# A change to a kernel

A Trainium2 kernel in raw Bass. Each change is traced through the code before it is run; then its result is given, and at the end why.

## The inputs

From the reference program:

~~~python
kernel_name = 'mk_sandwich_d1_jaxref_r4_cadaa4'
_drawn_inputs = setup_inputs
def setup_inputs(seed: int=0):
    np.random.seed(seed)
    _w = jnp.asarray
    def _L0_attn_setup():
        import math
        import jax, jax.numpy as jnp
        import numpy as np
        D_MODEL = 512
        NUM_HEADS = 16
        D_HEAD = D_MODEL // NUM_HEADS
        THETA = 10000.0
        def _rope_tables(seq_len, d_head):
            idx = jnp.arange(0, d_head, 2, dtype=jnp.float32)
            inv_freq = THETA ** (-idx / d_head)
            angles = jnp.arange(seq_len, dtype=jnp.float32)[:, None] * inv_freq[None, :]
            return (jnp.cos(angles), jnp.sin(angles))
        def _apply_rope(x, cos, sin):
            B, H, S, d = x.shape
            xp = x.reshape(B, H, S, d // 2, 2)
            xe, xo = (xp[..., 0], xp[..., 1])
            rot = jnp.stack([xe * cos - xo * sin, xe * sin + xo * cos], axis=-1)
            return rot.reshape(B, H, S, d)
        key = jax.random.key(seed)
        k_x, k_q, k_k, k_v, k_o = jax.random.split(key, 5)
        std = math.sqrt(2.0 / (D_MODEL + D_MODEL))
        x = jax.random.normal(k_x, (4, 512, D_MODEL), dtype=jnp.float32)
        Wq = jax.random.normal(k_q, (D_MODEL, D_MODEL), dtype=jnp.float32) * std
        Wk = jax.random.normal(k_k, (D_MODEL, D_MODEL), dtype=jnp.float32) * std
        Wv = jax.random.normal(k_v, (D_MODEL, D_MODEL), dtype=jnp.float32) * std
        Wo = jax.random.normal(k_o, (D_MODEL, D_MODEL), dtype=jnp.float32) * std
        return {'x': x, 'Wq': Wq, 'Wk': Wk, 'Wv': Wv, 'Wo': Wo}
    _L0_attn_in = _L0_attn_setup()
    def _L0_ffn_setup():
        import jax, jax.numpy as jnp
        import numpy as np
        E = 64
        K = 8
        D = 512
        F = 128
        FS = 128
        key = jax.random.key(seed)
        ks = jax.random.split(key, 9)
        s = 0.02
        return {'x': jax.random.normal(ks[0], (2, 256, D), jnp.float32), 'router_w': jax.random.normal(ks[1], (E, D), jnp.float32) * s, 'Wg': jax.random.normal(ks[2], (E, F, D), jnp.float32) * s, 'Wu': jax.random.normal(ks[3], (E, F, D), jnp.float32) * s, 'Wd': jax.random.normal(ks[4], (E, D, F), jnp.float32) * s, 'Wsg': jax.random.normal(ks[5], (FS, D), jnp.float32) * s, 'Wsu': jax.random.normal(ks[6], (FS, D), jnp.float32) * s, 'Wsd': jax.random.normal(ks[7], (D, FS), jnp.float32) * s, 'Wse': jax.random.normal(ks[8], (1, D), jnp.float32) * s}
    _L0_ffn_in = _L0_ffn_setup()
    _d = {'L0_attn_x': _L0_attn_in['x'], 'L0_attn_Wq': _L0_attn_in['Wq'], 'L0_attn_Wk': _L0_attn_in['Wk'], 'L0_attn_Wv': _L0_attn_in['Wv'], 'L0_attn_Wo': _L0_attn_in['Wo'], 'L0_ffn_router_w': _L0_ffn_in['router_w'], 'L0_ffn_Wg': _L0_ffn_in['Wg'], 'L0_ffn_Wu': _L0_ffn_in['Wu'], 'L0_ffn_Wd': _L0_ffn_in['Wd'], 'L0_ffn_Wsg': _L0_ffn_in['Wsg'], 'L0_ffn_Wsu': _L0_ffn_in['Wsu'], 'L0_ffn_Wsd': _L0_ffn_in['Wsd'], 'L0_ffn_Wse': _L0_ffn_in['Wse']}
    _x0 = _d['L0_attn_x']
    _d['L0_attn_x'] = jax.random.normal(jax.random.fold_in(jax.random.key(seed), 1), (4, 512, 512), dtype=_x0.dtype)
    del _x0
    return _d
def setup_inputs(seed=0):
    import zlib
    import numpy as np
    out = dict(_drawn_inputs(seed))
    spreads = {}
    factors = {}
    for name, (base, spread) in spreads.items():
        noise = np.random.default_rng([zlib.crc32(name.encode()), seed]).standard_normal(out[name].shape)
        drawn = base * np.exp(spread * noise) if base else spread * noise
        out[name] = jnp.asarray(drawn.astype(out[name].dtype))
    for name, factor in factors.items():
        out[name] = (out[name] * factor).astype(out[name].dtype)
    return out
~~~

## The kernel

This version passes the check below. Parts that the changes do not touch are left out, as marked.

~~~python
from contextlib import ExitStack
import numpy as np
import concourse.bass as bass
from concourse import mybir
FP32 = mybir.dt.float32
FP16 = mybir.dt.float16
INT32 = mybir.dt.int32
ACT = mybir.ActivationFunctionType
ALU = mybir.AluOpType
AX = mybir.AxisListType
P = 128
B, S, D = 4, 512, 512
H, DH = 16, 32
E, K, F = 64, 8, 128
THETA = 10000.0
EPS = 1e-5
TB = S // P
TILES = B * TB
DC = D // P
HG = P // DH
G = H // HG
QKV = 3 * P
GATEUP = 2 * F
MASKED = -1.0e38
SCALE = float(DH) ** -0.5
WCOLS = DC * GATEUP + D
NW = 8
XROW = D + E
HIGH = (B * S * K + E * (P - 1)) // P + 1
RING = 16
STEPPED = tuple(m for m in range(B * S // P * K) if m % 2 == 1)
# ... lines 32 to 37 stand in the diff
LEAD_QKT = 2
ON_ACT = 3
FIRST_STEPS = [("xt", 0), ("xt", 1), ("proj", 0), ("xt", 2), ("proj", 1), ("xt", 3), ("proj", 2), ("qkt", 0),
               ("proj", 3), ("qkt", 1)]
NOWHERE = TABLES * B * S
SUM_ON_PE = tuple(i for i in range(TILES) if i not in (0, 3, 5, 8, 10, 13, 15))
NORM_X_AT = (BLOCKS - 6, BLOCKS - 5, BLOCKS - 3, BLOCKS - 2)
def sandwich_kernel(nc, x, wqkv, wo, router, experts, rope, mask, ident, before, ones, upto, below,
                    steps, count, token, out):
    ctx = ExitStack()
    with ctx:
        def sb(name, shape, dtype=FP32):
            return ctx.enter_context(nc.sbuf_tensor(name, shape, dtype))
        def sem(name):
            return ctx.enter_context(nc.semaphore(name))
        x_sb = sb("x_sb", [P, TILES, D])
        attn_t = sb("attn_t", [P, TILES, G, P])
        x2_t = sb("x2_t", [P, DC, B * S])
# ... lines 56 to 59 left out
        ident_sb = sb("ident_sb", [P, P])
        before_sb = sb("before_sb", [P, P])
        ones_sb = sb("ones_sb", [P, P])
# ... lines 63 to 66 left out
        count_h = sb("count_h", [P, HIGH], FP16)
        token_sb = sb("token_sb", [P, TILES])
# ... lines 69 to 74 left out
        rt = sb("rt", [P, 5, TILES])
        slot_i = sb("slot_i", [P, TILES, K], INT32)
        part_i = sb("part_i", [P, 2, TILES, K], INT32)
        low_1 = sb("low_1", [P, RING, P], FP16)
# ... lines 79 to 81 left out
        pairs_i = sb("pairs_i", [1, 2], INT32)
# ... lines 83 to 85 left out
        token_i = sb("token_i", [P, COLS], INT32)
        idx = sb("idx", [P, DEEP, 2], INT32)
# ... lines 88 to 101 left out
        rows_t = work[:, 1152:2176].rearrange("p (a c n) -> p a c n", a=2, c=DC)
        gate = work[:, 3200:3456].rearrange("p (a n) -> p a n", a=2)
        hidden = work[:, 3456:3712].rearrange("p (a n) -> p a n", a=2)
        hidden_t = work[:, 3712:3968].rearrange("p (a n) -> p a n", a=2)
        up_s = work[:, 2176:2432].rearrange("p (a n) -> p a n", a=2)
        qkv_all = sb("qkv_all", [P, 2 * TB * QKV])
# ... lines 108 to 118 stand in the diff
        n_rep = qkv_all[0:E, 2496:2496 + P]
        past_end = qkv_all[0:E, 2624:2624 + HIGH]
        prob_e = wo_sb[:, 0:2, :].rearrange("p a n -> p (a n)").rearrange("p (t e) -> p t e", e=E)
        slots = wo_sb[:, 2:4, :].rearrange("p a n -> p (a n)").rearrange("p (t e) -> p t e", e=E)
        unchosen = work[:, 384:512].rearrange("p (a e) -> p a e", a=2)
        top_e = work[:, 512:512 + TILES * K].rearrange("p (t k) -> p t k", k=K)
# ... lines 125 to 132 stand in the diff
            big[:, 0:batch_sums], big[:, batch_sums:2 * batch_sums],
            x2_t[:, :, :].rearrange("p c n -> p (c n)")[:, 0:batch_sums],
            y_shared.rearrange("p t n -> p (t n)")[:, 0:batch_sums])]
# ... lines 136 to 139 left out
        x2_rows = nc.dram_tensor("x2_rows", (B * S, XROW), FP32).ap()
        all_sums = nc.dram_tensor("sum_rows", (TABLES * B * S, D), FP32).ap()
        sum_rows = [all_sums[p * B * S:(p + 1) * B * S, :] for p in range(TABLES)]
        all_sums_v = all_sums.rearrange("(s t p) d -> p t s d", s=TABLES, p=P)
        ps = ctx.enter_context(nc.psum_tensor("ps", [P, 8, 512], FP32))
# ... lines 145 to 183 left out
        s_own = sem("s_own")
# ... lines 185 to 193 left out
        s_x2t = sem("s_x2t")
# ... lines 195 to 200 left out
        s_sigmoid = sem("s_sigmoid")
# ... lines 202 to 212 left out
        s_row_ps = sem("s_row_ps")
        s_tables = sem("s_tables")
        s_high = sem("s_high")
# ... lines 216 to 226 stand in the diff
        s_sy = sem("s_sy")
        s_ready = sem("s_ready")
        s_idx = sem("s_idx")
# ... lines 230 to 239 left out
        s_y = sem("s_y")
# ... lines 241 to 244 left out
        s_lnd = sem("s_lnd")
        s_norm = sem("s_norm")
        s_fin = sem("s_fin")
# ... lines 248 to 253 stand in the diff
        s_scatter = [sem(f"s_scatter{p}") for p in range(TABLES)]
        s_sums = [sem(f"s_sums{i}") for i in range(TILES)]
        def sum_bank(i):
# ... lines 257 to 260 left out
        sums_v = [r.rearrange("(t p) d -> p t d", p=P) for r in sum_rows]
        x2_v = x2_rows.rearrange("(t p) d -> p t d", p=P)
        LOADS = [(ident_sb[:, :], ident), (rope_sb[:, :, :], rope),
                 (mask_sb[:, :], mask), (wo_sb[:, :, :], wo), (router_sb[:, :, :], router),
                 (before_sb[:, :], before), (ones_sb[:, :], ones), (upto_sb[:, :], upto), (below_sb[:, :], below),
# ... lines 266 to 273 left out
        def _(sp):
# ... lines 275 to 281 left out
            for b in range(1, B):
                sp.dma_start(x_sb[:, b * TB:(b + 1) * TB, :], x_v[:, b * TB:(b + 1) * TB, :]).then_inc(s_xin[b], 16)
            sp.dma_start(*LOADS[I_MASK]).then_inc(s_in[I_MASK], 16)
            sp.dma_start(wqkv_sb[:, :, 1, :], wqkv[:, :, 1, :]).then_inc(s_wqkv1, 16)
            sp.dma_start(wqkv_sb[:, :, 2:G, :], wqkv[:, :, 2:G, :]).then_inc(s_in[I_WQKV], 16)
            for i in range(I_WO, len(LOADS)):
                sp.dma_start(*LOADS[i]).then_inc(s_in[i], 16)
            sp.wait_ge(s_attn, ATT)
            for r in range(NW - 1):
                sp.dma_start(w_ring[:, r, :], experts[r]).then_inc(s_wl[r], 16)
            sp.dma_start(w_ring[:, NW - 1, :], experts[E]).then_inc(s_ws, 16)
            for i in range(TILES):
                sp.wait_ge(s_x2, i + 1)
                sp.dma_start(x2_v[:, i, 0:D], xn[:, i % 2, :]).then_inc(s_x2d[i % 2], 16)
# ... lines 296 to 306 stand in the diff
                    end = sp.value_load(ends_i[0:1, bass.ts(j * NW + r, 1)], min_val=1, max_val=HIGH)
                    sp.wait_ge(s_dn, end)
                    sp.dma_start(w_ring[:, r, :], experts[j * NW + (r + NW)]).then_inc(s_wl[r], 16)
                    if r >= 2:
                        sp.wait_ge(s_wl[r - 2], (j + 2) * 16)
                        sp.sem_inc(s_ready, 1)
                for r in range(NW - 2, NW):
                    sp.wait_ge(s_wl[r], (j + 2) * 16)
                    sp.sem_inc(s_ready, 1)
            sp.wait_ge(s_routed, 1)
            for i in range(TILES):
                sp.dma_start(sums_of(i), all_sums_v[:, i, :, :]).then_inc(s_sums[i], 16)
# ... lines 319 to 323 left out
        def _(pool):
# ... lines 325 to 361 left out
            for i in range(TILES + 4):
                if i < TILES:
                    pool.wait_ge(s_stat, i + 1)
                    pool.tensor_tensor(out=x_sb[:, i, :], in0=x_sb[:, i, :], in1=delta[:, i % 2, :],
                                       op=ALU.add).then_inc(s_x1, 1)
                if i == 0:
                    pool.memset(earlier[:, 0, :], 0.0).then_inc(s_first, 1)
                if i >= 4:
                    k = i - 4
                    pool.wait_ge(s_chosen, k + 1)
                    if k == 0:
                        pool.wait_ge(s_first, 1)
                    else:
# ... lines 375 to 405 stand in the diff
            last_sum = pool.to_reg(TABLES * B * S - 1)
# ... lines 407 to 431 stand in the diff
                scatter(c)
            with pool.Fori(0, full) as j:
                for c in range(DEEP):
# ... lines 435 to 437 left out
            pool.wait_ge(s_y, full * DEEP + (DEEP + 1))
            pool.wait_ge(s_scatter[0], (full * 2 + 4) * 16)
            pool.sem_inc(s_issue, 1)
            scatter(0)
            for q in range(DEEP):
                pool.wait_ge(s_gather[q], (full + (2 if q < 3 else 1)) * 16)
                pool.sem_inc(s_issue, 1)
# ... lines 445 to 453 left out
        def _(act):
# ... lines 455 to 511 left out
            for i in range(TILES + 3):
# ... lines 513 to 531 left out
                if 1 <= i <= TILES:
# ... lines 533 to 537 left out
                    act.activation(xn[:, r % 2, :], x_sb[:, r, :], ACT.Identity, bias=small[:, r % 4, 7:8],
                                   scale=small[:, r % 4, 6:7]).then_inc(s_x2, 1)
            act.wait_ge(s_log, TILES)
            act.activation(rt[:, 4, :], logits[:, :, E], ACT.Exp, scale=-1.0).then_inc(s_e2, 1)
# ... lines 542 to 545 left out
            def steps_of(n):
                for m in range(n * K, (n + 1) * K):
                    if m in STEPPED:
                        if m >= RING:
# ... lines 550 to 578 stand in the diff
                act.wait_ge(s_xg_ps, t + 1)
                act.activation(rows_t[:, p, :, :], ps[:, p, :].rearrange("p (c n) -> p c n", c=DC),
                               ACT.Copy).then_inc(s_xg, 1)
# ... lines 582 to 591 stand in the diff
                    silu(t, (c + 1) % 2)
                    turned(t + 2, (c + 1) % 2)
            act.preload_act_table(ACT.Sqrt)
            for i in range(TILES + 1):
# ... lines 596 to 598 left out
                if i >= 1:
# ... lines 600 to 602 left out
                    act.activation(sums_of(k)[:, 0, :], total, ACT.Identity, bias=moments[:, k, 0:1],
                                   scale=rstd[:, k:k + 1]).then_inc(s_norm, 1)
        @block.tensor
        def _(pe):
            def xt(b4, t, bank):
# ... lines 608 to 610 left out
                for c in range(DC):
                    mm = pe.transpose(bank[:, bass.ts(c, P)], xn[:, t % 2, bass.ts(c, P)], ident_sb[:, :])
                mm.then_inc(s_xt_ps, 1)
            def proj(n, g, t, bank, after_xt=None):
# ... lines 615 to 618 left out
                for c in range(DC):
                    mm = pe.matmul(bank[:, 0:QKV], x_t[:, c, bass.ts(t, P)], wqkv_sb[:, c, g % G, :],
                                   start=(c == 0), stop=(c == DC - 1))
                mm.then_inc(s_qkv_ps, 1)
            def qkt(n, t, k):
# ... lines 624 to 630 left out
                for c in range(2):
                    mm = pe.transpose(turn_bank[:, bass.ts(c, P)], roped[:, t % 2, bass.ts(c, P)], ident_sb[:, :])
# ... lines 633 to 714 left out
            def project(i):
                if i >= 2:
                    pe.wait_ge(s_stat, i - 1)
                for g in range(G):
                    mm = pe.matmul(ps[:, i % 2, :], attn_t[:, i, g, :], wo_sb[:, g, :], start=(g == 0), stop=(g == G - 1))
                mm.then_inc(s_y_ps, 1)
            def turn_x2(i):
                pe.wait_ge(s_x2, i + 1)
                if i >= 2:
                    pe.wait_ge(s_x2t, i - 1)
                for c in range(DC):
                    mm = pe.transpose(ps[:, 2 + i % 2, bass.ts(c, P)], xn[:, i % 2, bass.ts(c, P)], ident_sb[:, :])
                mm.then_inc(s_x2t_ps, 1)
            def route(i):
                pe.wait_ge(s_x2t, i + 1)
                if i >= 2:
                    pe.wait_ge(s_log, i - 1)
                for c in range(DC):
# ... lines 733 to 757 stand in the diff
                    pe.wait_ge(s_log, TILES)
                pe.transpose(ps[:, 4, 0:P], hidden[:, i % 2, :], ident_sb[:, :]).then_inc(s_sht, 1)
            def shared_down(i):
                pe.wait_ge(s_shte, i + 1)
                if i >= 1:
                    pe.wait_ge(s_sy, i)
                pe.matmul(ps[:, 5, :], hidden_t[:, i % 2, :], w_ring[:, NW - 1, DC * GATEUP:WCOLS],
                          start=True, stop=True).then_inc(s_sdn, 1)
            tables = ps[:, 7, :]
            def spread_rows(half):
                o = ps[:, half, :]
                pe.wait_ge(s_in[I_BEFORE], 16)
                pe.wait_ge(s_in[I_ONES], 16)
                pe.wait_ge(s_stat, TILES)
                pe.wait_ge(s_prefix, 8 * half + 8)
                mine = chosen[:, 8 * half:8 * half + 8, :].rearrange("p t e -> p (t e)")
                ahead = earlier[:, 8 * half:8 * half + 8, :].rearrange("p t e -> p (t e)")
                pe.matmul(o, before_sb[:, :], mine, start=True, stop=False)
                pe.matmul(o, ones_sb[:, :], ahead, start=False, stop=False)
            def count_rows():
                pe.wait_ge(s_prefix, TILES)
                pe.matmul(tables[0:E, 0:1], earlier[:, TILES, :], ones_sb[:, 0:1], start=True, stop=True).then_inc(s_cnt_ps, 1)
            def place_rows():
                for i in (I_UPTO, I_BELOW):
                    pe.wait_ge(s_in[i], 16)
                pe.wait_ge(s_cnt, 1)
                pe.matmul(tables[0:E, 8:9], upto_sb[:, :], n_col[:, 1:2], start=True, stop=True)
                pe.matmul(tables[0:1, 16:16 + E], n_col[:, 1:2], upto_sb[:, :], start=True, stop=True).then_inc(s_ends_ps, 1)
                for half in range(2):
                    below_8 = below_sb[:, :].rearrange("f (o e) -> f o e", o=1).broadcast_to([E, 8, E])
# ... lines 788 to 794 stand in the diff
                    if m in STEPPED:
                        pe.wait_ge(s_step, STEPPED.index(m) + 1)
                        mm = pe.matmul(ps[:, 7, 0:HIGH + 1], low_1[:, m % RING, :], high_1[:, m % RING, :],
                                       start=(m == STEPPED[0]), stop=(m == STEPPED[-1]))
                    else:
# ... lines 800 to 830 stand in the diff
                pe.load(slots_at, ring_i[0:1, bass.ts(j, 1), :].rearrange("o j k -> o (j k)"))
            def slot_of(k):
                return pe.snap(slots_at[k], min_val=0, max_val=NW - 1)
            def up(t, p, slot):
                pe.wait_ge(s_xg, t + 1)
                for c in range(DC):
                    mm = pe.matmul(ps[:, 2 + p, 0:GATEUP], rows_t[:, p, c, :], w_ring[:, slot, c * GATEUP:(c + 1) * GATEUP],
                                   start=(c == 0), stop=(c == DC - 1))
                mm.then_inc(s_gu, 1)
            def turn_hidden(t, p):
                pe.wait_ge(s_hid, t + 1)
                pe.transpose(ps[:, 4, 0:P], hidden[:, p, :], ident_sb[:, :]).then_inc(s_ht_ps, 1)
            def down(t, p, slot):
# ... lines 844 to 859 stand in the diff
                    down(t - 1, c % 2, slot_of(c))
                    turn_rows(t + 2, (c + 3) % DEEP, (j + (1 + (c + 3) // DEEP)) * 16)
                    turn_hidden(t, (c + 1) % 2)
                    up(t + 1, c % 2, slot_of(c + 2))
                load_slots(j + 1)
            down(quads * DEEP, 0, slot_of(0))
            for n, i in enumerate(SUM_ON_PE):
# ... lines 867 to 869 left out
                for p in range(TABLES):
                    mm = pe.matmul(sum_bank(i), ident_sb[:, :], sums_of(i)[:, p, :], start=(p == 0), stop=(p == TABLES - 1))
                mm.then_inc(s_sum_ps, 1)
        @block.vector
        def _(dve):
# ... lines 875 to 970 left out
            def step(ins):
                own[0] += 1
                ins.then_inc(s_own, 1)
                dve.wait_ge(s_own, own[0])
# ... lines 975 to 1035 left out
            dve.reciprocal(rt[:, 3, :], rt[:, 3, :]).then_inc(s_share, 1)
            dve.wait_ge(s_ends_ps, 1)
            dve.tensor_copy(n_col[:, 2:3], ps[0:E, 7, 8:9]).then_inc(s_own, 1)
            dve.tensor_scalar(ends_i[:, :], ps[0:1, 7, 16:16 + E], 1.0, None, ALU.add).then_inc(s_tables, 1)
            own[0] += 1
            bodies = rt[0:1, 0, 0:1]
            step(dve.tensor_scalar(bodies, ps[0:1, 7, 15 + E:16 + E], (DEEP - 3) / 2, 1.0 / DEEP, ALU.add, ALU.mult))
            step(dve.tensor_scalar(bodies, bodies, 8388608.0, None, ALU.add))
            dve.tensor_scalar(past_end, count_sb[0:E, 0:HIGH], n_col[:, 2:3], None, ALU.is_ge).then_inc(s_cnt, 1)
            dve.tensor_scalar(pairs_i[:, 0:1], bodies, -8388609.0, None, ALU.add).then_inc(s_own, 1)
            own[0] += 1
            dve.tensor_scalar(pairs_i[:, 1:2], bodies, -8388608.0, None, ALU.add).then_inc(s_tables, 1)
# ... lines 1048 to 1062 stand in the diff
            dve.tensor_scalar(part_i[:, 1], slot_i[:, :, :], 7, None, ALU.logical_shift_right).then_inc(s_own, 1)
            own[0] += 2
# ... lines 1065 to 1072 stand in the diff
            step(dve.tensor_scalar(col_i[:, 0:HIGH], tile_expert, float(E - 1), None, ALU.min))
            dve.tensor_scalar(weights_i[:, 0:HIGH], tile_expert, float(E - 1), 1.0, ALU.min, ALU.add).then_inc(s_tables, 1)
            by_body = col_i[:, :].rearrange("o (j k) -> o j k", k=DEEP)
            step(dve.tensor_scalar(ring_i[:, :, 0:DEEP], by_body, NW - 1, None, ALU.bitwise_and))
            dve.tensor_scalar(ring_i[:, 0:COLS // DEEP - 1, DEEP:DEEP + 2], by_body[:, 1:, 0:2], NW - 1, None,
# ... lines 1078 to 1107 stand in the diff
                return dve.value_load(col_i[0:1, bass.ts(t, 1)], min_val=0, max_val=E - 1)
# ... lines 1109 to 1115 stand in the diff
                dve.wait_ge(s_weight, t + 1)
                dve.scalar_tensor_tensor(out=hidden[:, p, :], in0=gate[:, p, :], scalar=wcol[:, p:p + 1],
                                         in1=ps[:, 2 + p, F:GATEUP], op0=ALU.mult, op1=ALU.mult).then_inc(s_hid, 1)
            def take_y(t, q, r):
# ... lines 1120 to 1139 stand in the diff
                    hide(t, (c + 1) % 2)
                    take_y(t - 1, c, (j * 2 + (c // TABLES + 1)) * 16)
                    take_hidden(t, (c + 1) % 2)
                    q = (c + 2) % DEEP
                    weight(t + 1, q, (j + (1 + (c + 2) // DEEP)) * 16)
                    stage_gather(t + (DEEP + 1), q)
            take_y(quads * DEEP, 0, (quads * 2 + 1) * 16)
# ... lines 1147 to 1170 left out
def _constants():
    idx = np.arange(0, DH, 2, dtype=np.float32)
# ... lines 1173 to 1181 left out
    tables = {
        "rope": rope, "mask": mask, "ident": np.eye(P),
        "before": p[:, None] < p[None, :],
        "ones": np.ones((P, P)),
        "upto": e[:, None] <= e[None, :],
        "below": P * (e[:, None] < e[None, :]),
# ... lines 1188 to 1220 left out
~~~

## The check

Each version is built for the chip and then run in the instruction-level simulator with its race detector on. The run must end, and the outputs must be finite and agree with the reference within bounds. A version can fail by a data race, a semaphore race, a deadlock, NaN or inf, wrong values, a read of memory that it has not written, or a refusal by the build. The simulator fills memory that was never written with NaN and refuses most reads of bytes that still belong to an earlier tile.

## Change 1, to the kernel above

~~~diff
--- before.py
+++ after.py
@@ -32,6 +32,11 @@
 DEEP = 6
 TABLES = 3
 COLS = HIGH + 2 * DEEP
+LATE = 3
+EARLY = TILES - LATE
+HEAD = DEEP + 2
+FILL_A = {3: 0, 4: 1, 5: 3, 6: 4, 7: 6, 8: 8, 9: 9, 10: 11, 11: 12, 12: 14}
+FILL_B = {4: 2, 6: 5, 7: 7, 9: 10, 11: 13, 12: 15}
 BLOCKS = G * TB
 ATT = B * BLOCKS
 LEAD_PROJ = 4
@@ -108,11 +113,11 @@
         qkv = qkv_all[:, :].rearrange("p (a t n) -> p a t n", a=2, t=TB)
         chosen = qkv_all[:, 0:1024].rearrange("p (t e) -> p t e", e=E)
         earlier = qkv_all[:, 1024:2048 + E].rearrange("p (t e) -> p t e", e=E)
-        table_f = qkv_all[:, 2112:2112 + HIGH]
-        table_z = qkv_all[:, 2112 + HIGH:2112 + 2 * HIGH]
-        high_1 = qkv_all[:, 0:RING * (HIGH + 1) // 2].bitcast(FP16).rearrange("p (a n) -> p a n", a=RING)
-        stepped_f = qkv_all[:, 2496:2496 + HIGH + 1]
-        step_d = qkv_all[:, 2752:2752 + HIGH]
+        table_f = qkv_all[:, 0:HIGH]
+        table_z = qkv_all[:, HIGH:2 * HIGH]
+        high_1 = qkv_all[:, 1024:1024 + RING * (HIGH + 1) // 2].bitcast(FP16).rearrange("p (a n) -> p a n", a=RING)
+        stepped_f = qkv_all[:, 384:384 + HIGH + 1]
+        step_d = qkv_all[:, 640:640 + HIGH]
         step_at = work[:, 640:640 + TILES * K].rearrange("p (t k) -> p t k", k=K)
         slot_f = work[:, 0:P].rearrange("p (t k) -> p t k", k=K)
         part_f = work[:, P:3 * P].rearrange("p (a t k) -> p a t k", a=2, k=K)
@@ -125,8 +130,9 @@
         probs_t = x2_t[:, 0:2, :].rearrange("p c n -> p (c n)").rearrange("p (a h k n) -> p a h k n", a=2, h=HG, k=TB)
         zeros = x2_t[:, 2:4, :]
         x2_flat = x2_t[:, :, :].rearrange("p c n -> p (c n)")
-        rows = x2_flat[:, 0:DEEP * XROW].rearrange("p (a n) -> p a n", a=DEEP)
-        y_sb = x2_flat[:, DEEP * XROW:DEEP * (XROW + D)].rearrange("p (a n) -> p a n", a=DEEP)
+        rows = [x2_t[:, q // 2, q % 2 * XROW:(q % 2 + 1) * XROW] for q in range(DEEP)]
+        y_sb = [x2_t[:, DC - 1, q * D:(q + 1) * D] for q in range(DC - 1)] + \
+            [x2_t[:, c, (DC - 1) * D:DC * D] for c in range(DEEP - DC + 1)]
         y_shared = attn_t[:, :, :, :].rearrange("p t g n -> p t (g n)")
         batch_sums = TABLES * TB * D
         sums = [a.rearrange("p (t s n) -> p t s n", s=TABLES, t=TB) for a in (
@@ -216,11 +222,13 @@
         s_step_at = sem("s_step_at")
         s_step = sem("s_step")
         s_one_used = sem("s_one_used")
+        s_head = sem("s_head")
         s_table = sem("s_table")
         s_sgu = sem("s_sgu")
         s_silu = sem("s_silu")
         s_up = sem("s_up")
         s_shid = sem("s_shid")
+        s_late = sem("s_late")
         s_sht = sem("s_sht")
         s_shte = sem("s_shte")
         s_sdn = sem("s_sdn")
@@ -248,6 +256,7 @@
         s_out = sem("s_out")
         s_x2d = [sem(f"s_x2d{p}") for p in range(2)]
         s_combd = sem("s_combd")
+        s_ysh = sem("s_ysh")
         s_wl = [sem(f"s_wl{r}") for r in range(NW)]
         s_ws = sem("s_ws")
         s_gather = [sem(f"s_gather{q}") for q in range(DEEP)]
@@ -296,11 +305,13 @@
             sp.wait_ge(s_comb, 1)
             with nc.allow_non_contiguous_dma(reason="64 weights beside each row"):
                 sp.dma_start(x2_v[:, :, D:XROW], prob_e).then_inc(s_combd, 16)
+            for r in range(NW - 1):
+                sp.wait_ge(s_wl[r], 16)
+                sp.sem_inc(s_ready, 1)
             sp.wait_ge(s_sdn, TILES)
             sp.dma_start(w_ring[:, NW - 1, :], experts[NW - 1]).then_inc(s_wl[NW - 1], 16)
-            for r in range(NW):
-                sp.wait_ge(s_wl[r], 16)
-                sp.sem_inc(s_ready, 1)
+            sp.wait_ge(s_wl[NW - 1], 16)
+            sp.sem_inc(s_ready, 1)
             sp.wait_ge(s_tables, 4)
             with sp.Fori(0, E // NW - 1) as j:
                 for r in range(NW):
@@ -375,31 +386,32 @@
                         pool.wait_ge(s_prefix, k)
                     pool.tensor_tensor(out=earlier[:, k + 1, :], in0=earlier[:, k, :], in1=chosen[:, k, :],
                                        op=ALU.add).then_inc(s_prefix, 1)
-            for i in range(TILES):
+            def keep_shared(lo, hi, done):
+                pool.wait_ge(s_sy, hi)
+                pool.dma_start(sums_v[0][:, lo:hi, :], y_shared[:, lo:hi, :]).then_inc(done, 16)
+            for i in range(EARLY):
                 pool.wait_ge(s_up, i + 1)
                 if i >= 2:
                     pool.wait_ge(s_sht, i - 1)
                 pool.tensor_tensor(out=hidden[:, i % 2, :], in0=gate[:, i % 2, :], in1=up_s[:, i % 2, :],
                                    op=ALU.mult).then_inc(s_shid, 1)
-                if i == 1:
+                if i == 7:
                     pool.wait_ge(s_e1, 1)
                     pool.tensor_tensor(out=prob_e, in0=prob_e, in1=chosen, op=ALU.mult).then_inc(s_masked_e, 1)
-                if i == 3:
+                if i == 8:
                     pool.wait_ge(s_share, 1)
                     pool.wait_ge(s_masked_e, 1)
                     share = rt[:, 3, :].rearrange("p (t o) -> p t o", o=1).broadcast_to([P, TILES, E])
                     pool.tensor_tensor(out=prob_e, in0=prob_e, in1=share, op=ALU.mult).then_inc(s_comb, 1)
-            for half in range(2):
-                pool.wait_ge(s_sy, 8 * half + 8)
-                pool.dma_start(sums_v[0][:, 8 * half:8 * half + 8, :],
-                               y_shared[:, 8 * half:8 * half + 8, :]).then_inc(s_scatter[0], 16)
-            def gather(q):
-                pool.indirect_dma_start(rows[:, q, :], None, x2_rows,
-                                        bass.IndirectOffsetOnAxis(ap=idx[:, q, 0:1], axis=0), bounds_check=last_row,
+                if i == 9:
+                    keep_shared(0, 6, s_scatter[0])
+            def gather(q, at):
+                pool.indirect_dma_start(rows[q], None, x2_rows,
+                                        bass.IndirectOffsetOnAxis(ap=at, axis=0), bounds_check=last_row,
                                         oob_is_err=False).then_inc(s_gather[q], 16)
             def scatter(q):
                 p = q % TABLES
-                pool.indirect_dma_start(all_sums, bass.IndirectOffsetOnAxis(ap=idx[:, q, 1:2], axis=0), y_sb[:, q, :],
+                pool.indirect_dma_start(all_sums, bass.IndirectOffsetOnAxis(ap=idx[:, q, 1:2], axis=0), y_sb[q],
                                         None, bounds_check=last_sum, oob_is_err=False,
                                         compute_op=ALU.add).then_inc(s_scatter[p], 16)
             last_row = pool.to_reg(B * S - 1)
@@ -407,25 +419,27 @@
             for p in range(2):
                 pool.wait_ge(s_x2d[p], 16 * (TILES // 2))
             pool.wait_ge(s_combd, 16)
-            pool.wait_ge(s_sht, TILES)
-            pool.wait_ge(s_shte, TILES)
             pool.wait_ge(s_tables, 4)
             full = pool.value_load(pairs_i[0:1, 0:1], min_val=(B * S * K // P + DEEP - 2) // DEEP - 1,
                                    max_val=(HIGH + DEEP - 2) // DEEP - 1)
+            keep_shared(6, 11, s_ysh)
+            pool.wait_ge(s_sgu, EARLY)
+            pool.wait_ge(s_head, 1)
             for t in range(DEEP + 1):
-                pool.wait_ge(s_idx, t + 1)
                 if t >= DEEP:
                     pool.wait_ge(s_xg_ps, t - DEEP + 1)
                     pool.wait_ge(s_weight, t - DEEP + 1)
-                gather(t % DEEP)
+                gather(t % DEEP, token_i[:, t:t + 1])
+            keep_shared(11, TILES, s_scatter[0])
+            pool.wait_ge(s_ysh, 16)
             def pass_tile(j, c, gathers):
                 t = j * DEEP + (c + 1)
                 if gathers:
-                    pool.wait_ge(s_idx, t + (DEEP + 1))
+                    pool.wait_ge(s_idx, t)
                     pool.wait_ge(s_xg_ps, t + 1)
                     pool.wait_ge(s_weight, t + 1)
                     pool.sem_inc(s_issue, 1)
-                    gather((c + 1) % DEEP)
+                    gather((c + 1) % DEEP, idx[:, (c + 1) % DEEP, 0:1])
                 pool.wait_ge(s_y, t)
                 pool.wait_ge(s_scatter[c % TABLES], (j * 2 + (c // TABLES + 2)) * 16)
                 pool.sem_inc(s_issue, 1)
@@ -550,29 +564,44 @@
                             act.wait_ge(s_one_used, m - RING + 1)
                         act.activation(high_1[:, m % RING, :], count_sb[:, :], ACT.Sign,
                                        bias=step_at[:, n, m % K:m % K + 1]).then_inc(s_step, 1)
-            for i in range(TILES + 1):
-                if i == 3:
-                    act.wait_ge(s_step_at, 1)
-                if i < TILES:
-                    act.wait_ge(s_sgu, i + 1)
+            def shared_gate(i):
+                act.wait_ge(s_sgu, i + 1)
+                bank = ps[:, 6 if i == 0 else 2 + i % 2, 0:GATEUP]
+                if i < EARLY:
                     if i >= 2:
                         act.wait_ge(s_shid, i - 1)
-                    act.activation(gate[:, i % 2, :], ps[:, 2 + i % 2, 0:F], ACT.Silu).then_inc(s_silu, 1)
-                    act.activation(up_s[:, i % 2, :], ps[:, 2 + i % 2, F:GATEUP], ACT.Copy).then_inc(s_up, 1)
-                if i >= 1:
-                    k = i - 1
-                    act.wait_ge(s_sht, k + 1)
-                    act.activation(hidden_t[:, k % 2, :], ps[:, 4, 0:P], ACT.Copy).then_inc(s_shte, 1)
-                    act.wait_ge(s_sdn, k + 1)
-                    if k == 0:
-                        act.wait_ge(s_sigmoid, 1)
-                    act.activation(y_shared[:, k, :], ps[:, 5, :], ACT.Copy, scale=rt[:, 4, k:k + 1]).then_inc(s_sy, 1)
-                if i >= 3:
-                    steps_of(i - 3)
-            for n in range(TILES - 2, TILES):
-                steps_of(n)
-            act.wait_ge(s_tables, 4)
-            quads = act.value_load(pairs_i[0:1, 1:2], min_val=(B * S * K // P + DEEP - 2) // DEEP, max_val=(HIGH + DEEP - 2) // DEEP)
+                    act.activation(gate[:, i % 2, :], bank[:, 0:F], ACT.Silu).then_inc(s_silu, 1)
+                    act.activation(up_s[:, i % 2, :], bank[:, F:GATEUP], ACT.Copy).then_inc(s_up, 1)
+                else:
+                    if i < EARLY + 2:
+                        act.wait_ge(s_shid, i - 1)
+                    else:
+                        act.wait_ge(s_late, i - EARLY - 1)
+                    act.activation(gate[:, i % 2, :], bank[:, 0:F], ACT.Silu).then_inc(s_silu, 1)
+            def shared_hidden(k):
+                act.wait_ge(s_sht, k + 1)
+                if k >= 2:
+                    act.wait_ge(s_sdn, k - 1)
+                act.activation(hidden_t[:, k % 2, :], ps[:, 4, 0:P], ACT.Copy).then_inc(s_shte, 1)
+            def shared_y(k):
+                act.wait_ge(s_sdn, k + 1)
+                if k == 0:
+                    act.wait_ge(s_sigmoid, 1)
+                act.activation(y_shared[:, k, :], ps[:, 5, :], ACT.Copy, scale=rt[:, 4, k:k + 1]).then_inc(s_sy, 1)
+            shared_gate(0)
+            for i in range(1, EARLY):
+                shared_gate(i)
+                shared_hidden(i - 1)
+                if i in FILL_B:
+                    steps_of(FILL_B[i])
+                shared_y(i - 1)
+                if i == 2:
+                    act.wait_ge(s_step_at, 1)
+                if i + 1 in FILL_A:
+                    steps_of(FILL_A[i + 1])
+                if i == 8:
+                    act.wait_ge(s_tables, 4)
+                    quads = act.value_load(pairs_i[0:1, 1:2], min_val=(B * S * K // P + DEEP - 2) // DEEP, max_val=(HIGH + DEEP - 2) // DEEP)
             def turned(t, p):
                 need = act.value_load(weights_i[0:1, bass.ts(t, 1)], min_val=1, max_val=E)
                 act.wait_ge(s_ready, need)
@@ -582,10 +611,23 @@
             def silu(t, p):
                 act.wait_ge(s_gu, t + 1)
                 act.activation(gate[:, p, :], ps[:, 2 + p, 0:F], ACT.Silu).then_inc(s_gate, 1)
+            shared_gate(13)
+            shared_hidden(12)
+            shared_gate(14)
+            shared_y(12)
+            shared_hidden(13)
+            shared_gate(15)
             turned(0, 0)
+            shared_y(13)
+            shared_hidden(14)
             turned(1, 1)
+            shared_y(14)
+            act.wait_ge(s_late, LATE - 1)
             silu(0, 0)
+            shared_hidden(15)
             turned(2, 0)
+            shared_y(15)
+            act.wait_ge(s_late, LATE)
             with act.Fori(0, quads) as j:
                 for c in range(DEEP):
                     t = j * DEEP + (c + 1)
@@ -733,25 +775,25 @@
                     mm = pe.matmul(ps[:, 4 + i % 2, 0:E + 1], x2_t[:, c, bass.ts(i, P)], router_sb[:, c, :],
                                    start=(c == 0), stop=(c == DC - 1))
                 mm.then_inc(s_log_ps, 1)
-            for i in range(TILES + 3):
-                if i < TILES:
-                    project(i)
-                if i >= 3:
-                    route(i - 3)
-                if 2 <= i < TILES + 2:
-                    turn_x2(i - 2)
             def shared_up(i):
-                if i >= 2:
+                bank = ps[:, 6 if i == 0 else 2 + i % 2, 0:GATEUP]
+                if 2 <= i < EARLY + 2:
                     pe.wait_ge(s_up, i - 1)
+                if i >= EARLY + 2:
+                    pe.wait_ge(s_late, i - EARLY - 1)
                 if i == 0:
                     pe.wait_ge(s_ws, 16)
-                    pe.wait_ge(s_x2t, TILES)
+                if i < 2:
+                    pe.wait_ge(s_x2t, 1 if i == 0 else TILES)
                 for c in range(DC):
-                    mm = pe.matmul(ps[:, 2 + i % 2, 0:GATEUP], x2_t[:, c, bass.ts(i, P)],
+                    mm = pe.matmul(bank, x2_t[:, c, bass.ts(i, P)],
                                    w_ring[:, NW - 1, c * GATEUP:(c + 1) * GATEUP], start=(c == 0), stop=(c == DC - 1))
                 mm.then_inc(s_sgu, 1)
             def shared_turn(i):
-                pe.wait_ge(s_shid, i + 1)
+                if i < EARLY:
+                    pe.wait_ge(s_shid, i + 1)
+                else:
+                    pe.wait_ge(s_late, i - EARLY + 1)
                 if i >= 1:
                     pe.wait_ge(s_shte, i)
                 if i == 0:
@@ -788,7 +830,8 @@
                     pe.matmul(ps[:, half, :], n_rep, below_8, start=False, stop=True).then_inc(s_slots_ps, 1)
             def tile_rows():
                 pe.wait_ge(s_cnt, 2)
-                pe.matmul(tables[0:1, 96:96 + HIGH], ones_sb[0:E, 0:1], past_end, start=True, stop=True).then_inc(s_row_ps, 1)
+                pe.wait_ge(s_step_at, 1)
+                pe.matmul(ps[0:1, 0, 0:HIGH], ones_sb[0:E, 0:1], past_end, start=True, stop=True).then_inc(s_row_ps, 1)
             def fill_table(n):
                 for m in range(n * K, (n + 1) * K):
                     pe.wait_ge(s_high, m + 1)
@@ -800,31 +843,39 @@
                         mm = pe.matmul(ps[:, 6, 0:HIGH], low_1[:, m % RING, :], high_1[:, m % RING, 0:HIGH],
                                        start=(m == 0), stop=(m == TILES * K - 2))
                     mm.then_inc(s_one_used, 1)
-            for i in range(TILES + 1):
+            for i in range(TILES + 3):
                 if i < TILES:
+                    project(i)
+                if i >= 3:
+                    route(i - 3)
+                if 2 <= i < TILES + 2:
+                    turn_x2(i - 2)
+                if i == TILES:
+                    spread_rows(0)
+                if i == TILES + 1:
+                    shared_up(0)
+            spread_rows(1)
+            count_rows()
+            shared_up(1)
+            place_rows()
+            for i in range(1, EARLY):
+                if i >= 2:
                     shared_up(i)
-                if i == 0:
-                    spread_rows(0)
-                    count_rows()
-                    spread_rows(1)
-                    place_rows()
-                if i >= 1:
-                    shared_turn(i - 1)
-                if i == 2:
+                shared_turn(i - 1)
+                if i == 3:
                     tile_rows()
-                if i >= 1:
-                    shared_down(i - 1)
-                if i >= 4 and i < TILES:
-                    fill_table(i - 4)
-            for n in range(TILES - 4, TILES):
-                fill_table(n)
+                if i in FILL_A:
+                    fill_table(FILL_A[i])
+                shared_down(i - 1)
+                if i in FILL_B:
+                    fill_table(FILL_B[i])
             def turn_rows(t, q, r):
                 p = q % 2
                 pe.wait_ge(s_gather[q], r)
                 if not isinstance(t, int) or t >= 2:
                     pe.wait_ge(s_xg, t - 1)
                 for c in range(DC):
-                    mm = pe.transpose(ps[:, p, bass.ts(c, P)], rows[:, q, bass.ts(c, P)], ident_sb[:, :])
+                    mm = pe.transpose(ps[:, p, bass.ts(c, P)], rows[q][:, bass.ts(c, P)], ident_sb[:, :])
                 mm.then_inc(s_xg_ps, 1)
             slots_at = [pe.alloc_register(f"weights_slot{k}") for k in range(DEEP + 2)]
             def load_slots(j):
@@ -844,16 +895,31 @@
                 pe.wait_ge(s_ht, t + 1)
                 pe.matmul(ps[:, 5 + p, :], hidden_t[:, p, :], w_ring[:, slot, DC * GATEUP:WCOLS],
                           start=True, stop=True).then_inc(s_dn, 1)
-            pe.wait_ge(s_table, 1)
             pe.sem_inc(s_dn, 1)
+            pe.wait_ge(s_tables, 4)
             quads = pe.value_load(pairs_i[0:1, 1:2], min_val=(B * S * K // P + DEEP - 2) // DEEP, max_val=(HIGH + DEEP - 2) // DEEP)
+            load_slots(0)
+            shared_up(13)
+            shared_turn(12)
+            shared_up(14)
+            shared_down(12)
+            shared_turn(13)
+            shared_up(15)
             turn_rows(0, 0, 16)
-            load_slots(0)
+            shared_down(13)
+            shared_turn(14)
             turn_rows(1, 1, 16)
+            shared_down(14)
+            pe.wait_ge(s_late, LATE - 1)
             up(0, 0, slot_of(0))
+            shared_turn(15)
             turn_rows(2, 2, 16)
+            shared_down(15)
+            pe.wait_ge(s_shte, TILES)
             turn_hidden(0, 0)
+            pe.wait_ge(s_late, LATE)
             up(1, 1, slot_of(1))
+            pe.wait_ge(s_sy, TILES)
             with pe.Fori(0, quads) as j:
                 for c in range(DEEP):
                     t = j * DEEP + (c + 1)
@@ -1048,15 +1114,12 @@
             dve.wait_ge(s_own, own[0])
             for half in range(2):
                 dve.wait_ge(s_slots_ps, half + 1)
-                dve.scalar_tensor_tensor(out=slots[:, 8 * half:8 * half + 8, :],
-                                         in0=ps[:, half, :].rearrange("p (t e) -> p t e", e=E), scalar=1.0,
-                                         in1=chosen[:, 8 * half:8 * half + 8, :], op0=ALU.add,
-                                         op1=ALU.mult).then_inc(s_own, 1)
-            own[0] += 2
-            dve.wait_ge(s_own, own[0])
-            for i in range(TILES):
-                dve.max(slot_f[:, i, :], slots[:, i, :]).then_inc(s_own, 1)
-            own[0] += TILES
+                step(dve.scalar_tensor_tensor(out=slots[:, 8 * half:8 * half + 8, :],
+                                              in0=ps[:, half, :].rearrange("p (t e) -> p t e", e=E), scalar=1.0,
+                                              in1=chosen[:, 8 * half:8 * half + 8, :], op0=ALU.add, op1=ALU.mult))
+                for i in range(8 * half, 8 * half + 8):
+                    dve.max(slot_f[:, i, :], slots[:, i, :]).then_inc(s_own, 1)
+                own[0] += 8
             dve.wait_ge(s_own, own[0])
             step(dve.tensor_scalar(slot_i[:, :, :], slot_f[:, :, :], -1.0, None, ALU.add))
             dve.tensor_scalar(part_i[:, 0], slot_i[:, :, :], P - 1, None, ALU.bitwise_and).then_inc(s_own, 1)
@@ -1065,8 +1128,22 @@
             dve.wait_ge(s_own, own[0])
             step(dve.tensor_copy(part_f[:, :, :, :], part_i[:, :, :, :]))
             dve.tensor_scalar(step_at, part_f[:, 1, :, :], 0.5, -1.0, ALU.add, ALU.mult).then_inc(s_step_at, 1)
+            def one_hots(n):
+                for m in range(n * K, (n + 1) * K):
+                    t, k = divmod(m, K)
+                    if m >= RING:
+                        dve.wait_ge(s_one_used, m - RING + 1)
+                    if m in STEPPED:
+                        dve.tensor_scalar(low_1[:, m % RING, :], count_h[:, 0:P], part_f[:, 0, t, k:k + 1],
+                                          token_sb[:, t:t + 1], ALU.is_equal, ALU.mult).then_inc(s_high, 1)
+                    else:
+                        dve.tensor_scalar(low_1[:, m % RING, :], count_h[:, 0:P], part_f[:, 0, t, k:k + 1], None, ALU.is_equal)
+                        dve.tensor_scalar(high_1[:, m % RING, 0:HIGH], count_h[:, :], part_f[:, 1, t, k:k + 1],
+                                          token_sb[:, t:t + 1], ALU.is_equal, ALU.mult).then_inc(s_high, 1)
+            one_hots(0)
+            one_hots(1)
             dve.wait_ge(s_row_ps, 1)
-            tile_expert = ps[0:1, 7, 96:96 + HIGH]
+            tile_expert = ps[0:1, 0, 0:HIGH]
             dve.memset(col_i[:, HIGH:COLS], E - 1).then_inc(s_own, 1)
             dve.memset(weights_i[:, HIGH:COLS], E).then_inc(s_own, 1)
             own[0] += 2
@@ -1078,30 +1155,34 @@
                               ALU.bitwise_and).then_inc(s_own, 1)
             own[0] += 1
             dve.memset(ring_i[:, COLS // DEEP - 1, DEEP:DEEP + 2], 0).then_inc(s_tables, 1)
+            dve.wait_ge(s_own, own[0])
+            dve.wait_ge(s_tables, 4)
+            for n in range(2, 12):
+                one_hots(n)
+            quads = dve.value_load(pairs_i[0:1, 1:2], min_val=(B * S * K // P + DEEP - 2) // DEEP, max_val=(HIGH + DEEP - 2) // DEEP)
+            for n in range(12, TILES):
+                one_hots(n)
+            def tokens(lo, hi):
+                step(dve.tensor_copy(stepped_f[:, lo:hi + 1], ps[:, 7, lo:hi + 1]))
+                step(dve.tensor_tensor(out=step_d[:, lo:hi], in0=stepped_f[:, lo + 1:hi + 1], in1=stepped_f[:, lo:hi],
+                                       op=ALU.subtract))
+                step(dve.scalar_tensor_tensor(out=table_f[:, lo:hi], in0=step_d[:, lo:hi], scalar=0.5, in1=ps[:, 6, lo:hi],
+                                              op0=ALU.mult, op1=ALU.add))
+                step(dve.tensor_scalar(table_z[:, lo:hi], table_f[:, lo:hi], 0.0, float(NOWHERE + 1), ALU.is_equal, ALU.mult))
+                return dve.scalar_tensor_tensor(out=token_i[:, lo:hi], in0=table_f[:, lo:hi], scalar=-1.0,
+                                                in1=table_z[:, lo:hi], op0=ALU.add, op1=ALU.add)
             dve.wait_ge(s_masked_e, 1)
-            for m in range(TILES * K):
-                t, k = divmod(m, K)
-                if m >= RING:
-                    dve.wait_ge(s_one_used, m - RING + 1)
-                if m in STEPPED:
-                    dve.tensor_scalar(low_1[:, m % RING, :], count_h[:, 0:P], part_f[:, 0, t, k:k + 1], token_sb[:, t:t + 1],
-                                      ALU.is_equal, ALU.mult).then_inc(s_high, 1)
-                else:
-                    dve.tensor_scalar(low_1[:, m % RING, :], count_h[:, 0:P], part_f[:, 0, t, k:k + 1], None, ALU.is_equal)
-                    dve.tensor_scalar(high_1[:, m % RING, 0:HIGH], count_h[:, :], part_f[:, 1, t, k:k + 1], token_sb[:, t:t + 1],
-                                      ALU.is_equal, ALU.mult).then_inc(s_high, 1)
             dve.wait_ge(s_one_used, TILES * K)
-            step(dve.tensor_copy(stepped_f, ps[:, 7, 0:HIGH + 1]))
-            step(dve.tensor_tensor(out=step_d, in0=stepped_f[:, 1:HIGH + 1], in1=stepped_f[:, 0:HIGH], op=ALU.subtract))
-            step(dve.scalar_tensor_tensor(out=table_f, in0=step_d, scalar=0.5, in1=ps[:, 6, 0:HIGH], op0=ALU.mult, op1=ALU.add))
-            step(dve.tensor_scalar(table_z, table_f, 0.0, float(NOWHERE + 1), ALU.is_equal, ALU.mult))
-            step(dve.scalar_tensor_tensor(out=token_i[:, 0:HIGH], in0=table_f, scalar=-1.0, in1=table_z,
-                                          op0=ALU.add, op1=ALU.add))
+            tokens(0, HEAD).then_inc(s_head, 1)
+            step(tokens(HEAD, HIGH))
             dve.memset(token_i[:, HIGH:COLS], NOWHERE).then_inc(s_table, 1)
-            dve.wait_ge(s_table, 1)
-            dve.wait_ge(s_tables, 4)
             wcol = small[:, 0, 0:2]
-            quads = dve.value_load(pairs_i[0:1, 1:2], min_val=(B * S * K // P + DEEP - 2) // DEEP, max_val=(HIGH + DEEP - 2) // DEEP)
+            def shared_late(i):
+                dve.wait_ge(s_silu, i + 1)
+                if i >= 2:
+                    dve.wait_ge(s_sht, i - 1)
+                dve.tensor_tensor(out=hidden[:, i % 2, :], in0=gate[:, i % 2, :], in1=ps[:, 2 + i % 2, F:GATEUP],
+                                  op=ALU.mult).then_inc(s_late, 1)
             def stage_gather(t, q):
                 dve.tensor_scalar(idx[:, q, 0:1], token_i[:, bass.ts(t, 1)], 0, None, ALU.add).then_inc(s_idx, 1)
             def expert_of(t):
@@ -1109,7 +1190,7 @@
             def weight(t, q, r):
                 col = expert_of(t)
                 dve.wait_ge(s_gather[q], r)
-                dve.tensor_scalar(wcol[:, q % 2:q % 2 + 1], rows[:, q, D:XROW][:, bass.ts(col, 1)], 1.0, None,
+                dve.tensor_scalar(wcol[:, q % 2:q % 2 + 1], rows[q][:, D:XROW][:, bass.ts(col, 1)], 1.0, None,
                                   ALU.mult).then_inc(s_weight, 1)
             def hide(t, p):
                 dve.wait_ge(s_gate, t + 1)
@@ -1120,20 +1201,26 @@
                 dve.wait_ge(s_dn, t + 2)
                 dve.wait_ge(s_scatter[q % TABLES], r)
                 dve.tensor_scalar(idx[:, q, 1:2], token_i[:, bass.ts(t, 1)], (q % TABLES) * B * S, None, ALU.add)
-                dve.tensor_scalar(y_sb[:, q, :], ps[:, 5 + q % 2, :], 1.0, None, ALU.mult).then_inc(s_y, 1)
+                dve.tensor_scalar(y_sb[q], ps[:, 5 + q % 2, :], 1.0, None, ALU.mult).then_inc(s_y, 1)
             def take_hidden(t, p):
                 dve.wait_ge(s_ht_ps, t + 1)
                 dve.tensor_scalar(hidden_t[:, p, :], ps[:, 4, 0:P], 1.0, None, ALU.mult).then_inc(s_ht, 1)
-            for t in range(DEEP):
-                stage_gather(t, t)
+            shared_late(13)
+            dve.wait_ge(s_table, 1)
+            shared_late(14)
             weight(0, 0, 16)
-            stage_gather(DEEP, 0)
+            shared_late(15)
+            dve.wait_ge(s_sht, TILES - 1)
             hide(0, 0)
+            dve.wait_ge(s_sdn, TILES - 1)
             take_hidden(0, 0)
             weight(1, 1, 16)
             stage_gather(DEEP + 1, 1)
-            for p in range(TABLES):
+            for p in range(1, TABLES):
                 dve.wait_ge(s_scatter[p], 32)
+            dve.wait_ge(s_scatter[0], 16)
+            dve.wait_ge(s_sht, TILES)
+            dve.wait_ge(s_sdn, TILES)
             with dve.Fori(0, quads) as j:
                 for c in range(DEEP):
                     t = j * DEEP + (c + 1)
~~~

### Trace

1. Diff inventory.
 - Constants: LATE=3, EARLY=13, HEAD=8, and the FILL maps.
 - `qkv_all` aliases move. `rows` and `y_sb` become views of `x2_t`. Semaphores `s_head`, `s_late`, `s_ysh` are new.
 - SP raises `s_ready` for slots 0..6 before the `s_sdn` wait.
 - Pool: 13 shared products, three `keep_shared` DMAs, and head gathers indexed from `token_i`.
 - ACT and PE: the shared expert is interleaved with fills and first routed tiles. Unit 0 uses bank 6 and tile rows use bank 0.
 - DVE: slots by half, one-hots split, tokens in two parts, `shared_late`, fewer staged indices, and a changed `s_scatter[0]` wait.

2. `qkv_all` layout. HIGH = (16384+8128)//128+1 = 192. `table_f` is 0:192, `table_z` 192:384, `stepped_f` 384:577, `step_d` 640:832. All lie in `chosen` (0:1024). Pool's last read of `chosen` raises `s_masked_e`, and DVE waits for it before `tokens`. `high_1` is 1024:2568, over `earlier` (1024:2112) and part of `n_rep` (2496:2624), not `past_end` (2624 up). Could a one-hot overwrite operands PE still needs? DVE waits `s_slots_ps` 1 and 2, after the matmuls that read them, before `s_step_at`; ACT waits `s_step_at`. Both writers are ordered.

3. `x2_t` views. `rows[q]` takes columns 0:1152 of chunks 0..2, token tiles 0..8. `y_sb[0..2]` takes chunk 3, 0:1536. `y_sb[3..5]` takes 1536:2048 of chunks 0..2. They are disjoint. Gathers wait `s_sgu` 13, so units 0..12 have been read; units 13..15 read columns from 1664, outside `rows`. In chunk 3 those columns are beyond 1536. `y_sb[3]` spans them, but its first write is far behind `s_sdn` 16, awaited by DVE before the loop.

4. PE early part. At i=16 `spread_rows(0)` waits `s_stat` 16 and `s_prefix` 8; routes 0..13 are already issued, so prefix 8 can arrive. `shared_up(0)` at i=17 writes bank 6. `fill_table(0)` writes bank 6 at i=3, after `shared_up(2)` waited `s_up` 1, which means ACT has read it. `shared_up(1)` uses bank 3 after `s_x2t` 16. The attention stage's last bank 6 access is left out. Groups open in banks 0 and 1 are not touched meanwhile.

5. Bank 0 for `tile_rows`: it waits `s_step_at`, so the slots in bank 0 have been read. DVE reads `tile_expert` after `s_row_ps`. `turn_rows(0)` overwrites bank 0 after `s_tables` 4, and increment 3 is the last reader. PE loads `ring_i` on that same count. Its copy of columns 6:8 raises only `s_own`, while the following memset raises the fourth `s_tables`. The VectorE queue is strict FIFO per the Trainium skill's TensorE page, so the memset finishing behind the copy is a reasonable ordering; the even one-hots rest on the same order (`low_1` without an increment, then `s_high`).

6. Fill order. PE runs 0; 1,2; 3; 4,5; 6,7; 8; 9,10; 11; 12,13; 14,15 for i=3..12. ACT emits steps in the same order. `steps_of(n)` needs fills through n-2: A8 at the end of ACT i=7 needs fill 6, PE's A fill at i=7; B10 at i=9 needs 8; A14 at the end of i=11 needs 12, A at i=11; B15 needs 13. None depends on a later ACT action. DVE does one-hots 0 and 1 without ring waits before waiting `s_row_ps`, and PE issues `tile_rows` before fill 0. No cycle.

7. Late units. `shared_up(13)` waits `s_up` 12, 14 waits 13, 15 waits `s_late` 1, each the previous reader of its bank. ACT gates 13, 14, 15 wait `s_shid` 12, 13 and `s_late` 1. `shared_late(i)` waits `s_silu` i+1, so ACT has left the bank, and `s_sht` i-1 frees `hidden`. `up(0)` waits `s_late` 2; `up(1)` waits 3. `hide(0,0)` waits `s_sht` 15; `take_hidden(0,0)` waits `s_sdn` 15. Bank 4 goes on after `s_shte` 16, bank 5 after `s_sy` 16.

8. Does that schedule hang? Gather 0 needs `s_head`, `s_sgu` 13, and `s_sy` 11 through the middle keep. PE then runs `turn_rows(0)`, `shared_down(13)`, `shared_turn(14)`. ACT's `turned(0,0)` needs `s_xg_ps` 1 and precedes `shared_y(13)`, which `shared_down(14)` needs. `turned(2,0)` precedes `shared_y(15)`, and PE issues `turn_rows(2)` before `shared_down(15)`. Slot 7 becomes ready only after `s_sdn` 16, but tiles 0..2 of experts averaging 256 rows need the first few slots. Everything advances.

9. Gather counts. Tiles 0..6 use `token_i` directly, and HEAD=8 covers them. `stage_gather(7,1)` is increment 1; the loop at t=1 waits `s_idx` 1 and gathers tile 7 from slot 1. At t=2 it waits 2. The offset is consistent.

10. `s_scatter[0]`. Pool issues `keep_shared(0, 6, s_scatter[0])` at i=9 and `keep_shared(11, TILES, s_scatter[0])` after gather 6. Is the first complete before the second is issued? Between them Pool waits `s_up`, `s_sht`, `s_x2d`, `s_combd`, `s_tables`, `s_sy`, `s_sgu`, `s_head`, `s_xg_ps`, `s_weight`. None of them is a wait on `s_scatter[0]` itself. The Trainium skill's DMA page says same-queue DMAs need not finish in order, and two in flight on one semaphore can fill each other's count.

11. Who waits at a partial count? Previously DVE waited 32 for every p, so `take_y`'s r=16 came after both increments. Now `dve.wait_ge(s_scatter[0], 16)` stands alone, then `take_y` at c=0 waits 16 again. Increments of the first and last keep are both 16 on this semaphore, with no wait on it between them. Pool itself waits 32 and `s_ysh` 16 before scatter 0, so table 0 data stays ordered. `y_sb[0]` has no earlier scatter, so no value is harmed; a fault, if there is one, is in the semaphore itself. Loads, weights and gathers each have their own semaphore, which fits a detector that objects to such sharing.

12. Remaining: `keep_shared(6,11)` has its own `s_ysh`. The three keeps cover 0:6, 6:11, 11:16 with no gap.

13. Weighing: buffers, banks, numbers and progress close. The one open place is the 16-wait on `s_scatter[0]` with two DMA increments. If the detector takes one Pool queue's completions as ordered, the version passes; by the stated DMA rule a semaphore race is the likelier report, though only narrowly.

Verdict before the run: it fails with a semaphore race (chance of passing: 45 in 100).

### Result

The version passed the check. It also gave the right result on a Trainium2 chip.

## Why change 1 passed

A near version failed with a data race:

~~~text
PsumBankConflict: PSUM bank conflict (core 0): Activation READ(ps) and the earlier PE WRITE(ps) both use PSUM bank 6, partitions 0-31, and nothing orders them: the earlier instruction is PE instruction #2253 and engine Activation is only synchronized with PE instructions through #2246.
Prior Instruction I-5214 :  PE Matmult out=[dt.float32@ps_set+3328:[[4096, 128], [1, 256]]] in=[dt.float32@big_set+11520:[[12288, 128], [1, 256]], dt.float32@x2_t_set+6272:[[8192, 128], [1, 128]]] start_tensor_calc=False stop_tensor_calc=True tile_size=(128, 128) tile_position=(0, 0)  update:S[s_sgu]++1
[cut]
~~~

From that version to this one:

~~~diff
--- before.py
+++ after.py
@@ -567,5 +567,5 @@
             def shared_gate(i):
                 act.wait_ge(s_sgu, i + 1)
-                bank = ps[:, 6, i * GATEUP:(i + 1) * GATEUP] if i < 2 else ps[:, 2 + i % 2, 0:GATEUP]
+                bank = ps[:, 6 if i == 0 else 2 + i % 2, 0:GATEUP]
                 if i < EARLY:
                     if i >= 2:
@@ -777,5 +777,5 @@
                 mm.then_inc(s_log_ps, 1)
             def shared_up(i):
-                bank = ps[:, 6, i * GATEUP:(i + 1) * GATEUP] if i < 2 else ps[:, 2 + i % 2, 0:GATEUP]
+                bank = ps[:, 6 if i == 0 else 2 + i % 2, 0:GATEUP]
                 if 2 <= i < EARLY + 2:
                     pe.wait_ge(s_up, i - 1)
@@ -785,7 +785,5 @@
                     pe.wait_ge(s_ws, 16)
                 if i < 2:
-                    pe.wait_ge(s_x2t, i + 1)
-                if i == 2:
-                    pe.wait_ge(s_x2t, TILES)
+                    pe.wait_ge(s_x2t, 1 if i == 0 else TILES)
                 for c in range(DC):
                     mm = pe.matmul(bank, x2_t[:, c, bass.ts(i, P)],
~~~

The easiest place to break was unit 0 of the shared expert, pulled forward while ACT is still behind. Here `bank = ps[:, 6 if i == 0 else 2 + i % 2, 0:GATEUP]` puts unit 0 in bank 6 and unit 1 in bank 3.

In the near version both used bank 6. Its message names PE's write at `ps_set+3328`. Bank 6 starts at 6 × 512 = 3072, so this is column 256, unit 1's half; the `x2_t_set+6272` operand (3 × 2048 + 128) confirms chunk 3 of tile 1. The activation's read in bank 6 is likely unit 0's `shared_gate` read, whose own wait is `s_sgu` 1, short of unit 1's write. Unit 1 has no `s_up` wait, because that starts at `2 <= i`. Different columns do not help: the Trainium skill's PSUM page sets the conflict by bank and 32-partition quadrant, and the message reports the same bank.

Bank 3 was last used by `turn_x2`, so unit 1 now waits `s_x2t` for `TILES`; unit 2's bank 2 is covered by that wait too. The next printed write to bank 6, `fill_table(0)`, follows `shared_up(2)`, which waits `s_up` 1, so ACT has read unit 0. The version also gave the right result on a chip.

The trace in hindsight. Steps 10 and 11 went wrong, and step 13 turned them into the forecast. They took the two stores on `s_scatter[0]` plus `dve.wait_ge(s_scatter[0], 16)` to be a reportable semaphore race.

The removed code already issued both halves of the shared output on `s_scatter[0]` with only an `s_sy` wait between them and none for the first store's completion, so sharing was no evidence of a report; only the wait at 16 was new. The DMA page's warning is about two in flight on one semaphore; here Pool issues the last keep after `s_xg_ps` 1, which PE raises behind gather 0's full count, and gather 0 follows the first keep on Pool's queue. Step 11 itself found that no data depends on the wait at 16, but that alone does not rule out a fault in the semaphore itself. `y_sb[0]` has no earlier scatter, and Pool's first scatter waits 32, the sum of both stores, and `s_ysh` 16. The checker accepted the wait; whether it orders completions of one Pool queue is not shown.

Step 5 leaned on strict FIFO for completion of the `ring_i` copy before the memset; that page line states queue order, so the step is an inference. Step 4 did reach the place that the near version broke.

To carry over. When a matmul is moved ahead of its reader's progress, check by whole PSUM bank which wait covers the previous unit's read. When a DMA wait is lowered to a partial count, ask whether each increment that it does not count is ordered after the wait or after the increments that it counts before calling it a failure.
